# Rescheduled value matmuls and row sums, a separate path for the last group, and a two-stage conditioning bias

A Trainium2 kernel in raw Bass, reviewed for correctness before it was run.

## The reference

~~~python
import numpy as np
import jax
import jax.numpy as jnp
def _softmax(x, axis=-1):
    return jax.nn.softmax(x, axis=axis)
def _gelu(x):
    return jax.nn.gelu(x, approximate=True)
def _silu(x):
    return jax.nn.silu(x)
def _sigmoid(x):
    return jax.nn.sigmoid(x)
def _layernorm(x, axis=-1, eps=1e-05):
    m = jnp.mean(x, axis=axis, keepdims=True)
    v = jnp.var(x, axis=axis, keepdims=True)
    return (x - m) / jnp.sqrt(v + eps)
def _scatter_add(tgt, idx, src, axis=0):
    return tgt.at[idx].add(src)
def _segment_sum(src, seg, n):
    return jax.ops.segment_sum(src, seg, n)
kernel_name = 'mk_cond_resid_d1_seqx_r2_6301cc'
def setup_inputs(seed: int=0):
    np.random.seed(seed)
    _w = jnp.asarray
    def _rec_inputs():
        import jax
        import jax.numpy as jnp
        _rk = jax.random.key(seed)
        x = -0.0002928 + 1 * jax.random.normal(jax.random.fold_in(_rk, 1), (8, 512, 512), jnp.float32)
        _lenS = 512 - jax.random.randint(jax.random.fold_in(_rk, 7), (8,), 0, max(1, 512 // 4) + 1, jnp.int32)
        _lenS2 = 512 - jax.random.randint(jax.random.fold_in(_rk, 8), (8,), 0, max(1, 512 // 4) + 1, jnp.int32)
        cond_1024 = 0.0061147 + 1.02565 * jax.random.normal(jax.random.fold_in(_rk, 11), (8, 512), jnp.float32)
        return (x, cond_1024)
    x, cond_1024 = _rec_inputs()
    def _L0_cond_setup():
        import jax, jax.numpy as jnp
        import numpy as np
        D_MODEL = 512
        NUM_HEADS = 16
        HEAD_DIM = D_MODEL // NUM_HEADS
        def _split_heads(t):
            B, S, _ = t.shape
            return t.reshape(B, S, NUM_HEADS, HEAD_DIM).transpose(0, 2, 1, 3)
        key = jax.random.key(seed)
        ks = jax.random.split(key, 8)
        B, S = (4, 512)
        scale = 1.0 / np.sqrt(D_MODEL)
        return {'x': jax.random.normal(ks[0], (B, S, D_MODEL), jnp.float32), 'tokens': jax.random.normal(ks[1], (B, 1, D_MODEL), jnp.float32), 'Wq': jax.random.normal(ks[2], (D_MODEL, D_MODEL), jnp.float32) * scale, 'bq': jnp.zeros((D_MODEL,), jnp.float32), 'Wk': jax.random.normal(ks[3], (D_MODEL, D_MODEL), jnp.float32) * scale, 'bk': jnp.zeros((D_MODEL,), jnp.float32), 'Wv': jax.random.normal(ks[4], (D_MODEL, D_MODEL), jnp.float32) * scale, 'bv': jnp.zeros((D_MODEL,), jnp.float32)}
    _L0_cond_all = _L0_cond_setup()
    _L0_cond_in = {k: v for k, v in _L0_cond_all.items() if k in ('Wq', 'bq', 'Wk', 'bk', 'Wv', 'bv')}
    del _L0_cond_all
    return {'x': x, 'cond_1024': cond_1024, 'L0_cond_Wq': _L0_cond_in['Wq'], 'L0_cond_bq': _L0_cond_in['bq'], 'L0_cond_Wk': _L0_cond_in['Wk'], 'L0_cond_bk': _L0_cond_in['bk'], 'L0_cond_Wv': _L0_cond_in['Wv'], 'L0_cond_bv': _L0_cond_in['bv']}
def reference(x, cond_1024, L0_cond_Wq, L0_cond_bq, L0_cond_Wk, L0_cond_bk, L0_cond_Wv, L0_cond_bv):
    import jax
    import jax.numpy as jnp
    def _L0_cond_ref(x, tokens, Wq, bq, Wk, bk, Wv, bv):
        import jax, jax.numpy as jnp
        import numpy as np
        D_MODEL = 512
        NUM_HEADS = 16
        HEAD_DIM = D_MODEL // NUM_HEADS
        def _split_heads(t):
            B, S, _ = t.shape
            return t.reshape(B, S, NUM_HEADS, HEAD_DIM).transpose(0, 2, 1, 3)
        Q = _split_heads(x @ Wq.T + bq)
        K = _split_heads(x @ Wk.T + bk)
        V = _split_heads(x @ Wv.T + bv)
        tQ = _split_heads(tokens @ Wq.T + bq)
        tK = _split_heads(tokens @ Wk.T + bk)
        cQ = Q + tQ
        cK = K + tK
        scores = jnp.einsum('bhqd,bhkd->bhqk', cQ, cK) / jnp.sqrt(jnp.float32(HEAD_DIM))
        attn = jax.nn.softmax(scores, axis=-1)
        out = jnp.einsum('bhqk,bhkd->bhqd', attn, V)
        B, H, S, hd = out.shape
        return out.transpose(0, 2, 1, 3).reshape(B, S, D_MODEL)
    x = x + _L0_cond_ref(x, cond_1024[:, None, :], L0_cond_Wq, L0_cond_bq, L0_cond_Wk, L0_cond_bk, L0_cond_Wv, L0_cond_bv)
    return x
_drawn_inputs = setup_inputs
def setup_inputs(seed=0):
    import zlib
    import numpy as np
    out = dict(_drawn_inputs(seed))
    spreads = {'L0_cond_bq': (0.0, 0.38), 'L0_cond_bk': (0.0, 0.8), 'L0_cond_bv': (0.0, 0.1)}
    factors = {}
    for name, (base, spread) in spreads.items():
        noise = np.random.default_rng([zlib.crc32(name.encode()), seed]).standard_normal(out[name].shape)
        drawn = base * np.exp(spread * noise) if base else spread * noise
        out[name] = jnp.asarray(drawn.astype(out[name].dtype))
    for name, factor in factors.items():
        out[name] = (out[name] * factor).astype(out[name].dtype)
    return out
~~~

## The kernel before

This version passed the check below.

~~~python
from contextlib import ExitStack
import concourse.bass as bass
from concourse import mybir
F32 = mybir.dt.float32
F32R = mybir.dt.float32r
ALU = mybir.AluOpType
ACT = mybir.ActivationFunctionType
AXX = mybir.AxisListType.X
P = 128
B, S, D = 8, 512, 512
H, HD = 16, 32
KC = D // P
G = B * KC
NSLOT = 3
NU = 4
SCALE = float(HD) ** -0.5
T = 19.4
MM = 0.213
PV = 1.0
MAX_AT, MAX_EACH = 0.0, 0.97
MT_AT = 17.5
BC_EACH = 0.9
SUM_AT = 10.5
INV_AT, INV_EACH = 2.0, 0.95
NORM_AT, NORM_EACH = 15.7, 0.8
EXP_AT = 0.7
EV_AT = 0.8
LO_AT = 0.5
def cond_attention(nc, xT, condT, wqT, wkT, wvT, bqT, bkT, bvT, outT):
    with ExitStack() as ctx:
        def sb(name, shape, dt=F32):
            return ctx.enter_context(nc.sbuf_tensor(name, shape, dt))
        def sem(name):
            return ctx.enter_context(nc.semaphore(name))
        Qs = sb("Qs", [P, NSLOT, 4, S], F32R)
        Ks = sb("Ks", [P, NSLOT, 4, S], F32R)
        Pt = sb("Pt", [P, NU, 4, S])
        A = sb("A", [P, 4, S])
        Wh = sb("Wh", [P, 3, KC, D], F32R)
        Wl = sb("Wl", [P, 3, KC, D], F32R)
        Xh = sb("Xh", [P, 2, KC, S], F32R)
        Xl = sb("Xl", [P, 2, KC, S], F32R)
        V = sb("V", [P, 2, KC, D])
        xr = sb("xr", [P, 2, S])
        hi = sb("hi", [P, 2, S], F32R)
        lo = sb("lo", [P, 2, S], F32R)
        res = sb("res", [P, S])
        rr = sb("rr", [P, S])
        ot = sb("ot", [P, S])
        rc = sb("rc", [P, 16])
        mf = sb("mf", [P, 2, 16])
        mx = sb("mx", [P, 2, 144], F32R)
        ident = sb("ident", [P, P], F32R)
        idf = sb("idf", [P, P])
        ones = sb("ones", [P, HD])
        ef = sb("ef", [P, 4])
        cT = sb("cT", [P, KC, B])
        bqk = sb("bqk", [P, 3, KC])
        tb = sb("tb", [P, 2, KC, B])
        bank = [ctx.enter_context(nc.psum_tensor(f"bank{i}", [P, 512], F32)) for i in range(8)]
        MXB = bank[0:2]
        STB = bank[2:4]
        OB = bank[4]
        RB = bank[5:8]
        d_c = sem("d_c")
        d_w = [[sem(f"d_w{i}{kc}") for kc in range(KC)] for i in range(3)]
        d_x0 = [sem(f"d_x0{kc}") for kc in range(KC)]
        d_x = [sem(f"d_x{i}") for i in range(2)]
        d_st = [sem(f"d_st{i}") for i in range(NSLOT)]
        d_res = sem("d_res")
        d_out = sem("d_out")
        p_c = sem("p_c")
        p_a = sem("p_a")
        a_w = sem("a_w")
        v_w = sem("v_w")
        a_x = sem("a_x")
        v_x = sem("v_x")
        a_hi = sem("a_hi")
        v_lo = sem("v_lo")
        a_v = sem("a_v")
        a_bc = sem("a_bc")
        a_e = sem("a_e")
        v_c = sem("v_c")
        v_tb = sem("v_tb")
        v_mx = sem("v_mx")
        v_mh = sem("v_mh")
        v_ml = sem("v_ml")
        v_f = sem("v_f")
        t_tb = sem("t_tb")
        t_pj = sem("t_pj")
        t_vj = sem("t_vj")
        t_mx = sem("t_mx")
        t_mt = sem("t_mt")
        t_st = sem("t_st")
        t_pv = sem("t_pv")
        t_l = sem("t_l")
        W_ORDER = [0, 1, 2]
        wdram = [wqT, wkT, wvT]
        prog = {k: [] for k in ("pe", "act", "dve", "pool", "sp")}
        def put(eng, time, body):
            prog[eng].append((time, len(prog[eng]), body))
        ring = []
        def turn(time, done):
            ring.append([time, done, None, None])
            return ring[-1]
        def wait(e, pair):
            if pair is not None:
                e.wait_ge(*pair)
        def hi_done(g, qk):
            return a_hi, 2 * g + qk + 1
        def lo_done(g, qk):
            return v_lo, 2 * g + qk + 1
        def x_ready(b, kc):
            return (a_x, KC * b + kc + 1), (v_x, KC * b + kc + 1)
        def stack_done(g):
            return d_st[g % NSLOT], 16 * 6 * (g // NSLOT + 1)
        def max_unit(g, qc, j):
            return 16 * g + 4 * qc + j + 1
        def st_unit(g, kc, j):
            return 16 * g + 4 * kc + j + 1
        FIN = 5
        def project_qk(g, qk, times, t_evac):
            b, c = divmod(g, KC)
            tn = turn(times[0], lo_done(g, qk))
            terms = [(Wh, Xh), (Wh, Xl), (Wl, Xh)]
            n = 0
            for kc in range(KC):
                for i, (w, x) in enumerate(terms):
                    def mm(e, kc=kc, i=i, w=w, x=x):
                        if kc == 0 and i == 0:
                            wait(e, tn[3])
                        if g == 0:
                            e.wait_ge(a_w, KC * qk + kc + 1)
                            e.wait_ge(v_w, KC * qk + kc + 1)
                        if c == 0:
                            for pair in x_ready(b, kc):
                                e.wait_ge(*pair)
                        m = e.matmul(tn[2][:, :], w[:, qk, kc, c * P:(c + 1) * P], x[:, b % 2, kc, :],
                                     start=(kc == 0 and i == 0), stop=(kc == KC - 1 and i == 2))
                        if kc == KC - 1 and i == 2:
                            m.then_inc(t_pj, 1)
                    put("pe", times[n], mm)
                    n += 1
            def ev_hi(e):
                e.wait_ge(t_pj, 2 * g + qk + 1)
                e.wait_ge(v_tb, KC * (qk + 1))
                if g >= 1:
                    e.wait_ge(*stack_done(g - 1))
                    e.wait_ge(*lo_done(g - 1, qk))
                e.activation(hi[:, qk, :], tn[2][:, :], ACT.Identity, bias=tb[:, qk, c, b:b + 1]).then_inc(a_hi, 1)
            def ev_lo(e):
                e.wait_ge(*hi_done(g, qk))
                if g >= 1:
                    e.wait_ge(*stack_done(g - 1))
                e.scalar_tensor_tensor(lo[:, qk, :], tn[2][:, :], tb[:, qk, c, b:b + 1],
                                       hi[:, qk, :].bitcast(F32), ALU.add, ALU.subtract).then_inc(v_lo, 1)
            put("act", t_evac, ev_hi)
            put("dve", t_evac + LO_AT, ev_lo)
            def stack(e):
                sl = g % NSLOT
                if qk == 0 and g >= NSLOT:
                    e.wait_ge(t_st, st_unit(g - NSLOT, KC - 1, 3))
                dst = (Qs, Ks)[qk]
                rows = ((hi, hi, lo), (hi, lo, hi))[qk]
                e.wait_ge(*hi_done(g, qk))
                for low in (False, True):
                    if low:
                        e.wait_ge(*lo_done(g, qk))
                    for r in range(3):
                        if (rows[r] is lo) != low:
                            continue
                        e.dma_start(dst[32 * r:32 * r + 32, sl, :, :].bitcast(F32),
                                    rows[r][:, qk, :].bitcast(F32)).then_inc(d_st[sl], 16)
            put("sp", t_evac + 1.0, stack)
        def project_v(g, times, t_evac):
            b, c = divmod(g, KC)
            tn = turn(times[0], (a_v, g + 1))
            terms = [(Xh, Wh), (Xl, Wh), (Xh, Wl)]
            n = 0
            for kc in range(KC):
                for i, (x, w) in enumerate(terms):
                    def mm(e, kc=kc, i=i, x=x, w=w):
                        if kc == 0 and i == 0:
                            wait(e, tn[3])
                        if g == 0:
                            e.wait_ge(a_w, KC * 2 + kc + 1)
                            e.wait_ge(v_w, KC * 2 + kc + 1)
                        if c == 0:
                            for pair in x_ready(b, kc):
                                e.wait_ge(*pair)
                        m = e.matmul(tn[2][:, :], x[:, b % 2, kc, c * P:(c + 1) * P], w[:, 2, kc, :],
                                     start=(kc == 0 and i == 0), stop=(kc == KC - 1 and i == 2))
                        if kc == KC - 1 and i == 2:
                            m.then_inc(t_vj, 1)
                    put("pe", times[n], mm)
                    n += 1
            def ev(e):
                e.wait_ge(t_vj, g + 1)
                if b >= 2:
                    e.wait_ge(t_pv, KC * (KC * (b - 2) + 3) + KC)
                e.activation(V[:, b % 2, c, :], tn[2][:, :], ACT.Copy).then_inc(a_v, 1)
            put("act", t_evac, ev)
        def split_x(b, kc, time):
            n = KC * b + kc
            def load(e):
                if n >= KC + 2:
                    e.wait_ge(v_x, n - 1)
                e.dma_start(xr[:, n % 2, :], xT[b, kc * P:(kc + 1) * P, :]).then_inc(d_x[n % 2], 16)
            def ahi(e):
                e.wait_ge(d_x[n % 2], 16 * ((n - KC) // 2 + 1))
                if b >= 2:
                    e.wait_ge(t_pj, 2 * KC * (b - 1))
                    e.wait_ge(t_vj, KC * (b - 1))
                e.activation(Xh[:, b % 2, kc, :], xr[:, n % 2, :], ACT.Copy).then_inc(a_x, 1)
            def vlo(e):
                e.wait_ge(a_x, n + 1)
                e.tensor_tensor(Xl[:, b % 2, kc, :], xr[:, n % 2, :], Xh[:, b % 2, kc, :].bitcast(F32),
                                ALU.subtract).then_inc(v_x, 1)
            put("sp", time - 4.0, load)
            put("act", time, ahi)
            put("dve", time + 0.5, vlo)
        def maxima(g, qc, j, time):
            u = max_unit(g, qc, j)
            ps = MXB[(u - 1) % 2]
            sl = g % NSLOT
            def mm(e):
                if u > 2:
                    e.wait_ge(v_mx, u - 2)
                if qc == 0 and j == 0:
                    e.wait_ge(*stack_done(g))
                e.matmul(ps[:, :], Qs[0:96, sl, j, qc * P:(qc + 1) * P], Ks[0:96, sl, j, :],
                         start=True, stop=True).then_inc(t_mx, 1)
            def red(e):
                e.wait_ge(t_mx, u)
                if g >= 2 and qc == 0 and j == 0:
                    e.wait_ge(v_ml, g - 1)
                e.reduce_max(mf[:, g % 2, 4 * qc + j:4 * qc + j + 1], ps[:, :], AXX).then_inc(v_mx, 1)
            put("pe", time, mm)
            put("dve", time + 0.4, red)
        def spread_maxima(g, time, t_last):
            sl = g % NSLOT
            tn = turn(time, (a_bc, 4 * g + 4))
            def part_hi(e):
                e.wait_ge(v_mx, 16 * (g + 1))
                if g >= 2:
                    e.wait_ge(t_mt, g - 1)
                e.tensor_copy(mx[:, g % 2, 96:112], mf[:, g % 2, :]).then_inc(v_mh, 1)
            def part_lo(e):
                e.wait_ge(v_mh, g + 1)
                e.tensor_tensor(mx[:, g % 2, 112:128], mf[:, g % 2, :], mx[:, g % 2, 96:112].bitcast(F32),
                                ALU.subtract).then_inc(v_ml, 1)
            put("dve", t_last + 0.45, part_hi)
            put("dve", t_last + 0.5, part_lo)
            def mm(e):
                wait(e, tn[3])
                e.wait_ge(v_ml, g + 1)
                e.wait_ge(v_c, 3)
                for qc in range(KC):
                    m = e.matmul(tn[2][:, qc * P:(qc + 1) * P], mx[:, g % 2, 4 * qc:4 * qc + P], ident[:, :],
                                 start=True, stop=True)
                m.then_inc(t_mt, 1)
            put("pe", time, mm)
            for j in range(4):
                def bc(e, j=j):
                    e.wait_ge(t_mt, g + 1)
                    if g >= NSLOT:
                        e.wait_ge(t_st, st_unit(g - NSLOT, KC - 1, 3))
                    e.activation(Qs[96:128, sl, j, :], tn[2][96:128, :], ACT.Copy).then_inc(a_bc, 1)
                put("act", time + 0.4 + BC_EACH * j, bc)
        def scores(g, kc, j, time):
            n = st_unit(g, kc, j)
            ps = STB[(n - 1) % 2]
            sl = g % NSLOT
            u = (KC * g + kc) % NU
            def mm(e):
                if n > 2:
                    e.wait_ge(a_e, n - 2)
                if kc == 0:
                    e.wait_ge(a_bc, 4 * g + j + 1)
                    e.wait_ge(p_c, 5 + NSLOT)
                e.matmul(ps[:, :], Ks[:, sl, j, kc * P:(kc + 1) * P], Qs[:, sl, j, :],
                         start=True, stop=True).then_inc(t_st, 1)
            def ex(e):
                e.wait_ge(t_st, n)
                if j == 0 and g >= 1:
                    e.wait_ge(t_pv, KC * (g - 1) + kc + 1)
                    e.wait_ge(p_a, 3 * (g - 1) + max(kc, 1))
                e.activation(Pt[:, u, j, :], ps[:, :], ACT.Exp, scale=SCALE).then_inc(a_e, 1)
            put("pe", time, mm)
            put("act", time + EXP_AT, ex)
        def sum_keys(g, kc, time):
            def add(e):
                e.wait_ge(a_e, st_unit(g, kc, 3))
                if kc == 1:
                    if g >= 1:
                        e.wait_ge(t_l, g)
                    first = Pt[:, (KC * g) % NU, :, :]
                else:
                    e.wait_ge(p_a, 3 * g + kc - 1)
                    first = A[:, :, :]
                e.tensor_tensor(A[:, :, :], first, Pt[:, (KC * g + kc) % NU, :, :], ALU.add).then_inc(p_a, 1)
            put("pool", time, add)
        def values(g, kc, time):
            b, c = divmod(g, KC)
            def mm(e):
                if kc == 0:
                    if g >= 1:
                        e.wait_ge(v_f, FIN * (g - 1) + 4)
                e.wait_ge(a_v, KC * b + kc + 1)
                e.wait_ge(a_e, st_unit(g, kc, 3))
                for j in range(4):
                    h = 4 * c + j
                    m = e.matmul(OB[32 * j:32 * j + 32, :], V[:, b % 2, kc, h * HD:(h + 1) * HD],
                                 Pt[:, (KC * g + kc) % NU, j, :], start=(kc == 0), stop=(kc == KC - 1))
                m.then_inc(t_pv, 1)
            put("pe", time, mm)
        def finish(g, time, start):
            b, c = divmod(g, KC)
            tn = turn(time, (v_f, FIN * g + 1))
            def mm(e):
                wait(e, tn[3])
                e.wait_ge(p_a, 3 * (g + 1))
                e.wait_ge(v_c, 3)
                for j in range(4):
                    m = e.matmul(tn[2][32 * j:32 * j + 32, :], ones[:, :], A[:, j, :], start=True, stop=True)
                m.then_inc(t_l, 1)
            put("pe", time, mm)
            def load(e):
                if g >= 1:
                    e.wait_ge(v_f, FIN * g)
                e.dma_start(res[:, :], xT[b, c * P:(c + 1) * P, :]).then_inc(d_res, 16)
            put("sp", start + 1.0, load)
            def f0(e):
                e.wait_ge(t_l, g + 1)
                if g >= 1:
                    e.wait_ge(v_f, FIN * g)
                e.transpose(rr[:, :], tn[2][:, :]).then_inc(v_f, 1)
            def f1(e):
                e.wait_ge(v_f, FIN * g + 1)
                e.reciprocal(rc[:, :], rr[:, :].rearrange("p (n i) -> p n i", i=32)[:, :, 0]).then_inc(v_f, 1)
            def f2(e):
                e.wait_ge(v_f, FIN * g + 2)
                e.transpose(rr[:, :].rearrange("p (n i) -> p n i", i=32),
                            rc[:, :].unsqueeze(2).to_broadcast([P, 16, 32])).then_inc(v_f, 1)
            def f3(e):
                e.wait_ge(v_f, FIN * g + 3)
                e.wait_ge(t_pv, KC * (g + 1))
                e.tensor_tensor(rr[:, :], OB[:, :], rr[:, :], ALU.mult).then_inc(v_f, 1)
            def f4(e):
                e.wait_ge(v_f, FIN * g + 4)
                e.wait_ge(d_res, 16 * (g + 1))
                if g >= 1:
                    e.wait_ge(d_out, 16 * g)
                e.scalar_tensor_tensor(ot[:, :], rr[:, :], bqk[:, 2, c:c + 1], res[:, :],
                                       ALU.add, ALU.add).then_inc(v_f, 1)
            for i, f in enumerate((f0, f1, f2, f3, f4)):
                put("dve", time + INV_AT + INV_EACH * i if i < 3 else start + NORM_AT + NORM_EACH * (i - 3), f)
            def store(e):
                e.wait_ge(v_f, FIN * (g + 1))
                e.dma_start(outT[b, c * P:(c + 1) * P, :], ot[:, :]).then_inc(d_out, 16)
            put("sp", start + NORM_AT + 2.0, store)
        T0 = -1000.0
        wraw = [Pt[:, i, :, :] for i in range(3)]
        xraw = Pt[:, 3, :, :]
        def first_loads(e):
            def w(i, kc):
                e.dma_start(wraw[i][:, kc, :], wdram[i][kc * P:(kc + 1) * P, :]).then_inc(d_w[i][kc], 16)
            for kc in range(KC):
                e.dma_start(xraw[:, kc, :], xT[0, kc * P:(kc + 1) * P, :]).then_inc(d_x0[kc], 16)
                w(0, kc)
            e.dma_start(cT[:, :, :], condT.rearrange("(k p) b -> p k b", p=P)).then_inc(d_c, 16)
            for i, bias in enumerate((bqT, bkT, bvT)):
                e.dma_start(bqk[:, i, :], bias).then_inc(d_c, 16)
            for i in (1, 2):
                for kc in range(KC):
                    w(i, kc)
        put("sp", T0, first_loads)
        def constants(e):
            e.memset(idf[:, :], 0.0).then_inc(p_c, 1)
            e.memset(ef[:, :], 0.0).then_inc(p_c, 1)
            e.wait_ge(p_c, 2)
            e.affine_select(out=idf[:, :], in_=idf[:, :], compare_op=ALU.not_equal, fill=1.0, base=0,
                            pattern=[[-1, P]], channel_multiplier=1).then_inc(p_c, 1)
            e.affine_select(out=ef[:, :], in_=ef[:, :], compare_op=ALU.not_equal, fill=-1.0, base=-96,
                            pattern=[[-1, 4]], channel_multiplier=1).then_inc(p_c, 1)
            e.wait_ge(p_c, 4)
            e.affine_select(out=ef[:, :], in_=ef[:, :], compare_op=ALU.not_equal, fill=-1.0, base=-112,
                            pattern=[[-1, 4]], channel_multiplier=1).then_inc(p_c, 1)
            e.wait_ge(p_c, 5)
            for sl in range(NSLOT):
                e.tensor_copy(Ks[96:128, sl, :, :],
                              ef[96:128, :].unsqueeze(2).to_broadcast([32, 4, S])).then_inc(p_c, 1)
        put("pool", T0, constants)
        def dve_first(e):
            e.memset(ones[:, :], 1.0).then_inc(v_c, 1)
            e.memset(mx[:, :, :].bitcast(F32), 0.0).then_inc(v_c, 1)
            e.wait_ge(p_c, 3)
            e.tensor_copy(ident[:, :], idf[:, :]).then_inc(v_c, 1)
            e.wait_ge(v_c, 3)
        def w_hi(e, i, kc):
            e.wait_ge(d_w[i][kc], 16)
            e.activation(Wh[:, i, kc, :], wraw[i][:, kc, :], ACT.Copy).then_inc(a_w, 1)
        def w_lo(e, i, kc):
            e.wait_ge(a_w, KC * i + kc + 1)
            e.tensor_tensor(Wl[:, i, kc, :], wraw[i][:, kc, :], Wh[:, i, kc, :].bitcast(F32),
                            ALU.subtract).then_inc(v_w, 1)
        def act_first(e):
            for kc in range(KC):
                e.wait_ge(d_x0[kc], 16)
                e.activation(Xh[:, 0, kc, :], xraw[:, kc, :], ACT.Copy).then_inc(a_x, 1)
                w_hi(e, 0, kc)
            for kc in range(KC):
                w_hi(e, 1, kc)
        def dve_splits(e):
            for kc in range(KC):
                e.wait_ge(a_x, kc + 1)
                e.tensor_tensor(Xl[:, 0, kc, :], xraw[:, kc, :], Xh[:, 0, kc, :].bitcast(F32),
                                ALU.subtract).then_inc(v_x, 1)
                w_lo(e, 0, kc)
            for kc in range(KC):
                w_lo(e, 1, kc)
        def bias(qk):
            def add(e):
                e.wait_ge(d_c, 64)
                e.wait_ge(t_tb, qk + 1)
                for c in range(KC):
                    e.tensor_scalar(tb[:, qk, c, :], tcond[qk][2][:, c * B:(c + 1) * B],
                                    bqk[:, qk, c:c + 1], bqk[:, qk, c:c + 1], ALU.add, ALU.add).then_inc(v_tb, 1)
            return add
        tcond = [turn(T0 + 16.0 + 10 * qk, (v_tb, KC * (qk + 1))) for qk in range(2)]
        def cond_bias(qk):
            def mm(e):
                wait(e, tcond[qk][3])
                e.wait_ge(d_c, 64)
                for kc in range(KC):
                    e.wait_ge(d_w[qk][kc], 16)
                for c in range(KC):
                    for kc in range(KC):
                        m = e.matmul(tcond[qk][2][:, c * B:(c + 1) * B], wraw[qk][:, kc, c * P:(c + 1) * P],
                                     cT[:, kc, :], start=(kc == 0), stop=(kc == KC - 1))
                m.then_inc(t_tb, 1)
            return mm
        put("dve", T0, dve_first)
        put("dve", T0 + 0.2, dve_splits)
        put("act", T0, act_first)
        for qk in range(2):
            first = T0 + 10.0 * (qk + 1)
            project_qk(0, qk, [first + 0.2 * n for n in range(3 * KC)], first + 7.0)
            put("pe", first + 6.0, cond_bias(qk))
            put("dve", first + 6.5, bias(qk))
        for kc in range(KC):
            put("act", T0 + 28.0 + 0.1 * kc, lambda e, kc=kc: w_hi(e, 2, kc))
            put("dve", T0 + 28.0 + 0.1 * kc, lambda e, kc=kc: w_lo(e, 2, kc))
        def step_plan(t):
            fixed = []
            if 0 <= t < G:
                fixed += [(T * n / 16, MM, ("st", n)) for n in range(16)]
            if t == -1:
                fixed += [(5.0 + 0.62 * n, MM, ("mx", n)) for n in range(16)]
                fixed.append((16.0, MM, ("mt", 0)))
            elif 0 <= t + 1 < G:
                fixed += [(MAX_AT + MAX_EACH * n, MM, ("mx", n)) for n in range(16)]
                fixed.append((MT_AT, MM, ("mt", 0)))
            for q in range(4):
                g, kc = divmod(4 * t + q - 3, 4)
                if 0 <= g < G:
                    fixed.append((T / 4 * (q + 1) - PV, PV, ("pv", (g, kc))))
            if 0 <= t - 1 < G:
                fixed.append((SUM_AT, PV, ("sum", 0)))
            fixed.sort()
            units = []
            if 0 < t + 2 < G:
                units += [("q", t + 2), ("k", t + 2)]
            units += [("v", g) for g in {-1: (0, 1), 0: (2, 3)}.get(t, (t + 3,) if 1 <= t < G - 3 else ())]
            fill = [(u, i) for u in units for i in range(3 * KC)]
            now, when = 0.0, {}
            while fixed or fill:
                if fixed and (fixed[0][0] <= now or not fill):
                    at, dur, what = fixed.pop(0)
                    now = max(now, at)
                else:
                    what, dur = fill.pop(0), MM
                when[what] = T * t + now
                now += dur
            return units, when
        for t in range(-1, G + 2):
            units, when = step_plan(t)
            for u in units:
                kind, g = u
                times = [when[u, i] for i in range(3 * KC)]
                if kind == "v":
                    project_v(g, times, times[-1] + EV_AT)
                else:
                    project_qk(g, "qk".index(kind), times, times[-1] + EV_AT)
            if 0 <= t + 1 < G:
                for n in range(16):
                    maxima(t + 1, n // 4, n % 4, when["mx", n])
                spread_maxima(t + 1, when["mt", 0], when["mx", 15])
            if 0 <= t < G:
                for n in range(16):
                    scores(t, n // 4, n % 4, when["st", n])
                for q in range(1, 4):
                    sum_keys(t, q, T * (t + (q + 1) / 4))
            for q in range(4):
                g, kc = divmod(4 * t + q - 3, 4)
                if 0 <= g < G:
                    values(g, kc, when["pv", (g, kc)])
            if 0 <= t - 1 < G:
                finish(t - 1, when["sum", 0], T * t)
            for b in range(1, B):
                for kc, (ds, x) in enumerate(((-1, 0.05), (-1, 0.35), (-1, 0.65), (0, 0.05))):
                    if t == KC * (b - 1) + ds:
                        split_x(b, kc, T * (t + x))
        ring.sort(key=lambda r: r[0])
        for n, r in enumerate(ring):
            r[2] = RB[n % 3]
            r[3] = ring[n - 3][1] if n >= 3 else None
        block = ctx.enter_context(nc.Block())
        def run(e, name):
            for _, _, body in sorted(prog[name], key=lambda x: x[:2]):
                body(e)
        @block.tensor
        def _(e):
            run(e, "pe")
        @block.scalar
        def _(e):
            run(e, "act")
        @block.vector
        def _(e):
            run(e, "dve")
        @block.gpsimd
        def _(e):
            run(e, "pool")
        @block.sync
        def _(e):
            run(e, "sp")
            e.wait_ge(d_out, 16 * G)
def kernel(x, cond_1024, L0_cond_Wq, L0_cond_bq, L0_cond_Wk, L0_cond_bk, L0_cond_Wv, L0_cond_bv):
    import numpy as np
    import concourse.bacc as bacc
    from concourse.bass_utils import run_bass_kernel_spmd
    def rows(a):
        return np.ascontiguousarray(np.asarray(a))
    def heads_inner(a):
        a = np.asarray(a)
        return a.reshape(KC, 4, HD, -1).transpose(0, 2, 1, 3).reshape(a.shape)
    arrays = {
        "xT": rows(np.asarray(x).transpose(0, 2, 1)),
        "condT": rows(np.asarray(cond_1024).T),
        "wqT": rows(heads_inner(L0_cond_Wq).T),
        "wkT": rows(heads_inner(L0_cond_Wk).T),
        "wvT": rows(np.asarray(L0_cond_Wv).T),
        "bqT": rows(heads_inner(L0_cond_bq).reshape(KC, P).T),
        "bkT": rows(heads_inner(L0_cond_bk).reshape(KC, P).T),
        "bvT": rows(np.asarray(L0_cond_bv).reshape(KC, P).T),
    }
    nc = bacc.Bacc("TRN2", target_bir_lowering=False, num_devices=1)
    args = [nc.dram_tensor(n, a.shape, mybir.dt.from_np(a.dtype), kind="ExternalInput").ap()
            for n, a in arrays.items()]
    out = nc.dram_tensor("outT", (B, D, S), F32, kind="ExternalOutput").ap()
    cond_attention(nc, *args, out)
    r = run_bass_kernel_spmd(nc, [arrays], core_ids=[0])
    return np.ascontiguousarray(r.results[0]["outT"].transpose(0, 2, 1))
~~~

## The change

The change shortens the critical path of the hand-scheduled attention pipeline. The value matmuls of a group go out in two pairs, the row sum and normalisation follow sooner, and all value projections of batch 0 run in the prologue. The last group accumulates its outputs and row sums directly on TensorE in the two idle maxima banks, so it needs no GpSimd sums. The conditioning bias becomes four wide matmuls with a zero-padded `cT`, one copy out of PSUM, and four short matmuls against a selection matrix `sel` that add the four partial sums.

~~~diff
--- before.py
+++ after.py
@@ -19,11 +19,13 @@
 PV = 1.0
 MAX_AT, MAX_EACH = 0.0, 0.97
 MT_AT = 17.5
 BC_EACH = 0.9
-SUM_AT = 10.5
+PV01_AT, PV23_AT = 17.4, 8.4
+SUM_AT = 8.6
+LAST_AT = 6.0
 INV_AT, INV_EACH = 2.0, 0.95
-NORM_AT, NORM_EACH = 15.7, 0.8
+NORM_AT, NORM_EACH = 13.5, 0.8
 EXP_AT = 0.7
 EV_AT = 0.8
 LO_AT = 0.5
 def cond_attention(nc, xT, condT, wqT, wkT, wvT, bqT, bkT, bvT, outT):
@@ -53,9 +55,10 @@
         ident = sb("ident", [P, P], F32R)
         idf = sb("idf", [P, P])
         ones = sb("ones", [P, HD])
         ef = sb("ef", [P, 4])
-        cT = sb("cT", [P, KC, B])
+        cT = sb("cT", [P, KC, 32])
+        sel = sb("sel", [P, B])
         bqk = sb("bqk", [P, 3, KC])
         tb = sb("tb", [P, 2, KC, B])
         bank = [ctx.enter_context(nc.psum_tensor(f"bank{i}", [P, 512], F32)) for i in range(8)]
         MXB = bank[0:2]
@@ -70,8 +73,11 @@
         d_res = sem("d_res")
         d_out = sem("d_out")
         p_c = sem("p_c")
         p_a = sem("p_a")
+        p_s = sem("p_s")
+        a_tc = sem("a_tc")
+        t_last = sem("t_last")
         a_w = sem("a_w")
         v_w = sem("v_w")
         a_x = sem("a_x")
         v_x = sem("v_x")
@@ -253,9 +259,9 @@
             put("dve", t_last + 0.5, part_lo)
             def mm(e):
                 wait(e, tn[3])
                 e.wait_ge(v_ml, g + 1)
-                e.wait_ge(v_c, 3)
+                e.wait_ge(v_c, 4)
                 for qc in range(KC):
                     m = e.matmul(tn[2][:, qc * P:(qc + 1) * P], mx[:, g % 2, 4 * qc:4 * qc + P], ident[:, :],
                                  start=True, stop=True)
                 m.then_inc(t_mt, 1)
@@ -301,8 +307,10 @@
                 e.tensor_tensor(A[:, :, :], first, Pt[:, (KC * g + kc) % NU, :, :], ALU.add).then_inc(p_a, 1)
             put("pool", time, add)
         def values(g, kc, time):
             b, c = divmod(g, KC)
+            if g == G - 1:
+                return last_values(kc, time)
             def mm(e):
                 if kc == 0:
                     if g >= 1:
                         e.wait_ge(v_f, FIN * (g - 1) + 4)
@@ -313,26 +321,43 @@
                     m = e.matmul(OB[32 * j:32 * j + 32, :], V[:, b % 2, kc, h * HD:(h + 1) * HD],
                                  Pt[:, (KC * g + kc) % NU, j, :], start=(kc == 0), stop=(kc == KC - 1))
                 m.then_inc(t_pv, 1)
             put("pe", time, mm)
+        def last_values(kc, time):
+            def mm(e):
+                if kc == 0:
+                    e.wait_ge(v_mx, 16 * G)
+                e.wait_ge(a_e, st_unit(G - 1, kc, 3))
+                for j in range(4):
+                    h = H - 4 + j
+                    e.matmul(MXB[0][32 * j:32 * j + 32, :], V[:, (B - 1) % 2, kc, h * HD:(h + 1) * HD],
+                             Pt[:, (KC * (G - 1) + kc) % NU, j, :], start=(kc == 0), stop=(kc == KC - 1))
+                for j in range(4):
+                    m = e.matmul(MXB[1][32 * j:32 * j + 32, :], ones[:, :],
+                                 Pt[:, (KC * (G - 1) + kc) % NU, j, :], start=(kc == 0), stop=(kc == KC - 1))
+                m.then_inc(t_last, 1)
+            put("pe", time, mm)
         def finish(g, time, start):
             b, c = divmod(g, KC)
-            tn = turn(time, (v_f, FIN * g + 1))
+            last = g == G - 1
+            tn = [0, None, MXB[1], None] if last else turn(time, (v_f, FIN * g + 1))
+            O = MXB[0] if last else OB
             def mm(e):
                 wait(e, tn[3])
                 e.wait_ge(p_a, 3 * (g + 1))
-                e.wait_ge(v_c, 3)
+                e.wait_ge(v_c, 4)
                 for j in range(4):
                     m = e.matmul(tn[2][32 * j:32 * j + 32, :], ones[:, :], A[:, j, :], start=True, stop=True)
                 m.then_inc(t_l, 1)
-            put("pe", time, mm)
+            if not last:
+                put("pe", time, mm)
             def load(e):
                 if g >= 1:
                     e.wait_ge(v_f, FIN * g)
                 e.dma_start(res[:, :], xT[b, c * P:(c + 1) * P, :]).then_inc(d_res, 16)
             put("sp", start + 1.0, load)
             def f0(e):
-                e.wait_ge(t_l, g + 1)
+                wait(e, (t_last, KC) if last else (t_l, g + 1))
                 if g >= 1:
                     e.wait_ge(v_f, FIN * g)
                 e.transpose(rr[:, :], tn[2][:, :]).then_inc(v_f, 1)
             def f1(e):
@@ -343,10 +368,10 @@
                 e.transpose(rr[:, :].rearrange("p (n i) -> p n i", i=32),
                             rc[:, :].unsqueeze(2).to_broadcast([P, 16, 32])).then_inc(v_f, 1)
             def f3(e):
                 e.wait_ge(v_f, FIN * g + 3)
-                e.wait_ge(t_pv, KC * (g + 1))
-                e.tensor_tensor(rr[:, :], OB[:, :], rr[:, :], ALU.mult).then_inc(v_f, 1)
+                wait(e, (t_last, KC) if last else (t_pv, KC * (g + 1)))
+                e.tensor_tensor(rr[:, :], O[:, :], rr[:, :], ALU.mult).then_inc(v_f, 1)
             def f4(e):
                 e.wait_ge(v_f, FIN * g + 4)
                 e.wait_ge(d_res, 16 * (g + 1))
                 if g >= 1:
@@ -367,16 +392,23 @@
                 e.dma_start(wraw[i][:, kc, :], wdram[i][kc * P:(kc + 1) * P, :]).then_inc(d_w[i][kc], 16)
             for kc in range(KC):
                 e.dma_start(xraw[:, kc, :], xT[0, kc * P:(kc + 1) * P, :]).then_inc(d_x0[kc], 16)
                 w(0, kc)
-            e.dma_start(cT[:, :, :], condT.rearrange("(k p) b -> p k b", p=P)).then_inc(d_c, 16)
+            e.wait_ge(v_c, 1)
+            e.dma_start(cT[:, :, 0:B], condT.rearrange("(k p) b -> p k b", p=P)).then_inc(d_c, 16)
             for i, bias in enumerate((bqT, bkT, bvT)):
                 e.dma_start(bqk[:, i, :], bias).then_inc(d_c, 16)
             for i in (1, 2):
                 for kc in range(KC):
                     w(i, kc)
         put("sp", T0, first_loads)
         def constants(e):
+            e.memset(sel[:, :], 0.0).then_inc(p_s, 1)
+            e.wait_ge(p_s, 1)
+            for j in range(4):
+                e.affine_select(out=sel[:, :], in_=sel[:, :], compare_op=ALU.not_equal, fill=1.0, base=-32 * j,
+                                pattern=[[-1, B]], channel_multiplier=1).then_inc(p_s, 1)
+                e.wait_ge(p_s, j + 2)
             e.memset(idf[:, :], 0.0).then_inc(p_c, 1)
             e.memset(ef[:, :], 0.0).then_inc(p_c, 1)
             e.wait_ge(p_c, 2)
             e.affine_select(out=idf[:, :], in_=idf[:, :], compare_op=ALU.not_equal, fill=1.0, base=0,
@@ -391,13 +423,14 @@
                 e.tensor_copy(Ks[96:128, sl, :, :],
                               ef[96:128, :].unsqueeze(2).to_broadcast([32, 4, S])).then_inc(p_c, 1)
         put("pool", T0, constants)
         def dve_first(e):
+            e.memset(cT[:, :, :], 0.0).then_inc(v_c, 1)
             e.memset(ones[:, :], 1.0).then_inc(v_c, 1)
             e.memset(mx[:, :, :].bitcast(F32), 0.0).then_inc(v_c, 1)
             e.wait_ge(p_c, 3)
             e.tensor_copy(ident[:, :], idf[:, :]).then_inc(v_c, 1)
-            e.wait_ge(v_c, 3)
+            e.wait_ge(v_c, 4)
         def w_hi(e, i, kc):
             e.wait_ge(d_w[i][kc], 16)
             e.activation(Wh[:, i, kc, :], wraw[i][:, kc, :], ACT.Copy).then_inc(a_w, 1)
         def w_lo(e, i, kc):
@@ -421,33 +454,50 @@
                 w_lo(e, 1, kc)
         def bias(qk):
             def add(e):
                 e.wait_ge(d_c, 64)
-                e.wait_ge(t_tb, qk + 1)
+                e.wait_ge(t_tb, 2 * qk + 2)
                 for c in range(KC):
                     e.tensor_scalar(tb[:, qk, c, :], tcond[qk][2][:, c * B:(c + 1) * B],
                                     bqk[:, qk, c:c + 1], bqk[:, qk, c:c + 1], ALU.add, ALU.add).then_inc(v_tb, 1)
             return add
-        tcond = [turn(T0 + 16.0 + 10 * qk, (v_tb, KC * (qk + 1))) for qk in range(2)]
+        tpart = [turn(T0 + 16.0 + 10 * qk, (a_tc, qk + 1)) for qk in range(2)]
+        tcond = [turn(T0 + 16.5 + 10 * qk, (v_tb, KC * (qk + 1))) for qk in range(2)]
+        part = [rr, ot]
         def cond_bias(qk):
             def mm(e):
-                wait(e, tcond[qk][3])
+                wait(e, tpart[qk][3])
                 e.wait_ge(d_c, 64)
                 for kc in range(KC):
                     e.wait_ge(d_w[qk][kc], 16)
+                e.wait_ge(v_c, 4)
+                for kc in range(KC):
+                    m = e.matmul(tpart[qk][2][32 * kc:32 * kc + 32, :], cT[:, kc, :], wraw[qk][:, kc, :],
+                                 start=True, stop=True)
+                m.then_inc(t_tb, 1)
+            def mm2(e):
+                wait(e, tcond[qk][3])
+                e.wait_ge(a_tc, qk + 1)
+                e.wait_ge(p_s, 5)
                 for c in range(KC):
-                    for kc in range(KC):
-                        m = e.matmul(tcond[qk][2][:, c * B:(c + 1) * B], wraw[qk][:, kc, c * P:(c + 1) * P],
-                                     cT[:, kc, :], start=(kc == 0), stop=(kc == KC - 1))
+                    m = e.matmul(tcond[qk][2][:, c * B:(c + 1) * B], part[qk][:, c * P:(c + 1) * P], sel[:, :],
+                                 start=True, stop=True)
                 m.then_inc(t_tb, 1)
-            return mm
+            return mm, mm2
+        def copy_part(qk):
+            def cp(e):
+                e.wait_ge(t_tb, 2 * qk + 1)
+                e.activation(part[qk][:, :], tpart[qk][2][:, :], ACT.Copy).then_inc(a_tc, 1)
+            return cp
         put("dve", T0, dve_first)
         put("dve", T0 + 0.2, dve_splits)
         put("act", T0, act_first)
         for qk in range(2):
             first = T0 + 10.0 * (qk + 1)
             project_qk(0, qk, [first + 0.2 * n for n in range(3 * KC)], first + 7.0)
-            put("pe", first + 6.0, cond_bias(qk))
+            put("pe", first + (-0.1 if qk else 6.0), cond_bias(qk)[0])
+            put("act", first + 6.1, copy_part(qk))
+            put("pe", first + 6.5, cond_bias(qk)[1])
             put("dve", first + 6.5, bias(qk))
         for kc in range(KC):
             put("act", T0 + 28.0 + 0.1 * kc, lambda e, kc=kc: w_hi(e, 2, kc))
             put("dve", T0 + 28.0 + 0.1 * kc, lambda e, kc=kc: w_lo(e, 2, kc))
@@ -460,19 +510,20 @@
                 fixed.append((16.0, MM, ("mt", 0)))
             elif 0 <= t + 1 < G:
                 fixed += [(MAX_AT + MAX_EACH * n, MM, ("mx", n)) for n in range(16)]
                 fixed.append((MT_AT, MM, ("mt", 0)))
-            for q in range(4):
-                g, kc = divmod(4 * t + q - 3, 4)
-                if 0 <= g < G:
-                    fixed.append((T / 4 * (q + 1) - PV, PV, ("pv", (g, kc))))
-            if 0 <= t - 1 < G:
-                fixed.append((SUM_AT, PV, ("sum", 0)))
+            if 0 <= t - 1 < G - 1:
+                fixed += [(PV23_AT, PV, ("pv", (t - 1, 2))), (PV23_AT, PV, ("pv", (t - 1, 3))),
+                          (SUM_AT, PV, ("sum", 0))]
+            if 0 <= t < G - 1:
+                fixed += [(PV01_AT, PV, ("pv", (t, 0))), (PV01_AT, PV, ("pv", (t, 1)))]
+            if t == G - 1:
+                fixed += [(LAST_AT + T / 4 * kc, 2 * PV, ("pv", (t, kc))) for kc in range(KC)]
             fixed.sort()
             units = []
             if 0 < t + 2 < G:
                 units += [("q", t + 2), ("k", t + 2)]
-            units += [("v", g) for g in {-1: (0, 1), 0: (2, 3)}.get(t, (t + 3,) if 1 <= t < G - 3 else ())]
+            units += [("v", g) for g in ((0, 1, 2, 3) if t == -1 else (t + 3,) if 1 <= t < G - 3 else ())]
             fill = [(u, i) for u in units for i in range(3 * KC)]
             now, when = 0.0, {}
             while fixed or fill:
                 if fixed and (fixed[0][0] <= now or not fill):
@@ -482,9 +533,9 @@
                     what, dur = fill.pop(0), MM
                 when[what] = T * t + now
                 now += dur
             return units, when
-        for t in range(-1, G + 2):
+        for t in range(-1, G):
             units, when = step_plan(t)
             for u in units:
                 kind, g = u
                 times = [when[u, i] for i in range(3 * KC)]
@@ -498,16 +549,18 @@
                 spread_maxima(t + 1, when["mt", 0], when["mx", 15])
             if 0 <= t < G:
                 for n in range(16):
                     scores(t, n // 4, n % 4, when["st", n])
-                for q in range(1, 4):
+                for q in range(1, 4 if t < G - 1 else 0):
                     sum_keys(t, q, T * (t + (q + 1) / 4))
-            for q in range(4):
-                g, kc = divmod(4 * t + q - 3, 4)
-                if 0 <= g < G:
-                    values(g, kc, when["pv", (g, kc)])
-            if 0 <= t - 1 < G:
+            for g in (t - 1, t):
+                for kc in range(KC):
+                    if ("pv", (g, kc)) in when:
+                        values(g, kc, when["pv", (g, kc)])
+            if 0 <= t - 1 < G - 1:
                 finish(t - 1, when["sum", 0], T * t)
+            if t == G - 1:
+                finish(t, when["pv", (t, KC - 1)] + PV, T * (t + 0.5))
             for b in range(1, B):
                 for kc, (ds, x) in enumerate(((-1, 0.05), (-1, 0.35), (-1, 0.65), (0, 0.05))):
                     if t == KC * (b - 1) + ds:
                         split_x(b, kc, T * (t + x))
~~~

## The check

The check is the build for the chip, then a run in the instruction-level simulator with its race detector on. The run must end, and the outputs must be finite and agree with the reference within bounds. The ways it can end:

A. it passes
B. a data race: two accesses to the same memory (SBUF, PSUM or DRAM) that nothing orders, a PSUM bank conflict among them
C. a semaphore race: a wait that different increments can meet, or an increment or clear that is not ordered with a wait and can change what the wait sees
D. deadlock or hang: instructions wait on each other for ever, whether the build finds the cycle, the simulator stops, or the run times out
E. NaN or inf turns up in an output or on the way
F. wrong values: finite, but they differ from the reference by more than the check allows
G. a read of memory that was never written or still holds another tile's data, or an access out of bounds
H. the build refuses the kernel: no space, an operand or instruction that the hardware rules do not allow, or a check of the builder such as low-precision accumulation
I. the chip stops the program with an error

## The review, before the run

Each engine's program is the list of bodies sorted by planned time (`sorted(prog[name], key=lambda x: x[:2])`). A changed constant therefore changes program order, and order within a queue is the main risk.

**Conditioning prologue: safe.**
- DVE's memset of `cT` is the first `v_c` increment. SP waits `v_c` 1 before the DMA into `cT[:, :, 0:B]`, and PE waits `d_c` 64 and `v_c` 4.
- All former waits on `v_c` 3 became 4, which matches the four increments.
- `sel[32j+b, b] = 1` is correct, and its five `p_s` increments match `wait_ge(p_s, 5)`.
- PE issues the four `t_tb` increments at T0+16.0, 16.5, 19.9 and 26.5. The waits 2qk+1 and 2qk+2 fit.
- Ring order is q0, tpart0, tcond0, k0, tpart1, tcond1. Moving tpart1's matmul ahead of k0 needs only `a_tc` 1, already reachable.
- `rr` and `ot` serve as scratch. DVE waits `t_tb` 2 and 4 in `bias` before `finish` writes them.

**Space, V and X: safe.**
- SBUF comes to about 205 KiB per partition, under the roughly 208 KiB usable per the Trainium skill's SBUF page.
- V's reuse wait (`t_pv` for batch b-2) is still reached: group 3's last value matmul is in step 4, and V of group 8 is evacuated in step 5.
- The t = -1 plan takes 89 × 0.213 = 18.96, within T.

**`finish` on DVE: the least trustworthy place.** Bodies f0 to f2 sit at `time + INV_AT + INV_EACH * i`, while f3 and f4 sit at `start + NORM_AT + NORM_EACH * (i - 3)`. Here `time = when["sum", 0]` and `start = T*t`.

Step 1 works out as follows, relative to T:
- Fill and fixed matmuls run without gaps, so the first slot at or after 8.4 is 40 × 0.213 = 8.52.
- pv(0,2) goes at 8.52 and pv(0,3) at 9.52.
- Score unit 7 (due 8.4875, before 8.6) goes at 10.52, and the sum at 10.733.
- `SUM_AT = 8.6` is thus not the real time, because the two 1.0 value slots sort ahead of it.
- f0 is at 12.733, f1 at 13.683 and f2 at 14.633.
- `NORM_AT` is now 13.5, so f3 is at 13.5 and f4 at 14.3.

DVE's program order is therefore f0, f3, f1, f4, f2. For g = 0, f3 begins with `e.wait_ge(v_f, FIN * g + 3)`, that is `v_f` ≥ 3. Only f0 has incremented it, so the value is 1.

The missing increments come from f1 and f2, which are later in the same in-order queue. No other engine increments `v_f`, so DVE waits on itself for ever.

The bound does not depend on the fill. The sum can never be planned before 8.4 + 2.0 = 10.4, so f2 is at 14.3 or later, always after 13.5. The old `NORM_AT = 15.7` left f3 behind f2.

PE then stalls behind DVE: the later `maxima` reductions stop, and pv(1,0) waits `v_f` ≥ 4.

The last group repeats the fault. Its f0 is at 23.55 after T·31, while f3 is at 9.7 + 13.5 = 23.2.

**A second fault, reached only later.** pv(t,0) and pv(t,1) at 17.4 push the maxima transpose to 19.4 and score unit 15 to 19.613, past the step's end.
- In step 31, which has no maxima, score (31,0) is planned at T·31 + 0, ahead of score (30,15) at T·30 + 19.613.
- The exponentials swap as well, so `a_e` 496 is reached before group 30's last exponential has run. `sum_keys(30, 3)` could then read `Pt` while ACT writes it.
- Rounding gives the same swap at steps 5 to 6. Up to step 4 the planned times tie exactly, and the index keeps the right order.
- These would be data races, but the stop in step 1 comes first.

**Last group's PSUM: otherwise sound.** `MXB` is taken only after `v_mx` 16·G. Each quadrant starts at kc = 0 and stops at kc = 3. `t_last` reaches KC, and `last_values` is ordered by `a_e`.

**Numerics.** The bias stays fp32 end to end; nothing in it is suspicious.

Chances: A 2%, B 3%, C 1%, D 91%, E 0.5%, F 1%, G 0.5%, H 0.5%, I 0.5%.

Forecast: D

## The result

The version deadlocked.

~~~text
DeadlockException: Deadlock detected!
simulate(): machine quiescent with 9 timeline(s) still parked — deadlock:
  core 0 I-10098: parked on SemWait { wait: SyncWait { sync_type: semaphore, id: 143, ant_name: Some("v_f"), wait_mode: sem_ge_imm, wait_value: Some(5), wait_reg: None }, receive_overhead_ns: 0 }
  core 0 I-5735: parked on SemWait { wait: SyncWait { sync_type: semaphore, id: 149, ant_name: Some("t_st"), wait_mode: sem_ge_imm, wait_value: Some(29), wait_reg: None }, receive_overhead_ns: 4 }
  core 0 I-609: parked on DeviceAcquire { device: Engine { engine: PE, component: WAIT_STAGE }, role: OTHER, parts: DeviceParts { mask: 65535, mode: 0 } }
  core 0 I-609: parked on SemWait { wait: SyncWait { sync_type: semaphore, id: 140, ant_name: Some("v_mx"), wait_mode: sem_ge_imm, wait_value: Some(46), wait_reg: None }, receive_overhead_ns: 29 }
  core 0 I-611: parked on DeviceAcquire { device: Engine { engine: PE, component: WAIT_STAGE }, role: OTHER, parts: DeviceParts { mask: 65535, mode: 0 } }
  core 0 I-613: parked on DeviceAcquire { device: Engine { engine: PE, component: WAIT_STAGE }, role: OTHER, parts: DeviceParts { mask: 65535, mode: 0 } }
  core 0 I-7939: parked on SemWait { wait: SyncWait { sync_type: semaphore, id: 143, ant_name: Some("v_f"), wait_mode: sem_ge_imm, wait_value: Some(3), wait_reg: None }, receive_overhead_ns: 11 }
  core 0 I-9763: parked on SemWait { wait: SyncWait { sync_type: semaphore, id: 137, ant_name: Some("a_e"), wait_mode: sem_ge_imm, wait_value: Some(32), wait_reg: None }, receive_overhead_ns: 8 }
  Core 0: DVE waits for an instruction of its own.
  Core 0: DVE is stuck at I-7939 (EventSemaphore, just before kernel.py:373): v_f (Sem143) is 1 and must be >= 3. DVE I-7940 (TensorTensor, kernel.py:373) would add 1, but comes 1 instruction after this wait, on the same engine; 158 more instructions would add to it.
  Core 0: PL is stuck at I-9763 (EventSemaphore, just before kernel.py:307): a_e (Sem137) is 28 and must be >= 32. ACT I-5736 (Activation, kernel.py:294) would add 1, but comes 1 instruction after I-5735, where ACT is stuck; 483 more instructions would add to it.
  Core 0: ACT is stuck at I-5735 (EventSemaphore, just before kernel.py:294): t_st (Sem149) is 28 and must be >= 29. PE I-611 (Matmult, kernel.py:287) would add 1, but comes 1 instruction after I-609, where PE is stuck; 483 more instructions would add to it.
[cut]
~~~

## The repair

A later version passed the same check. Against the failing version:

~~~diff
--- before.py
+++ after.py
@@ -14,16 +14,17 @@
 NSLOT = 3
 NU = 4
 SCALE = float(HD) ** -0.5
-T = 19.4
+T = 19.9
 MM = 0.213
-PV = 1.0
+PV = 0.93
 MAX_AT, MAX_EACH = 0.0, 0.97
 MT_AT = 17.5
 BC_EACH = 0.9
 PV01_AT, PV23_AT = 17.4, 8.4
 SUM_AT = 8.6
 LAST_AT = 6.0
-INV_AT, INV_EACH = 2.0, 0.95
+FIRST_MAX = 1.3
+INV_AT, INV_EACH = 0.8, 0.95
 NORM_AT, NORM_EACH = 13.5, 0.8
 EXP_AT = 0.7
 EV_AT = 0.8
@@ -378,12 +379,13 @@
                     e.wait_ge(d_out, 16 * g)
                 e.scalar_tensor_tensor(ot[:, :], rr[:, :], bqk[:, 2, c:c + 1], res[:, :],
                                        ALU.add, ALU.add).then_inc(v_f, 1)
+            norm = max(start + NORM_AT, time + INV_AT + INV_EACH * 3)
             for i, f in enumerate((f0, f1, f2, f3, f4)):
-                put("dve", time + INV_AT + INV_EACH * i if i < 3 else start + NORM_AT + NORM_EACH * (i - 3), f)
+                put("dve", time + INV_AT + INV_EACH * i if i < 3 else norm + NORM_EACH * (i - 3), f)
             def store(e):
                 e.wait_ge(v_f, FIN * (g + 1))
                 e.dma_start(outT[b, c * P:(c + 1) * P, :], ot[:, :]).then_inc(d_out, 16)
-            put("sp", start + NORM_AT + 2.0, store)
+            put("sp", norm + 2.0, store)
         T0 = -1000.0
         wraw = [Pt[:, i, :, :] for i in range(3)]
         xraw = Pt[:, 3, :, :]
@@ -460,18 +462,16 @@
                     e.tensor_scalar(tb[:, qk, c, :], tcond[qk][2][:, c * B:(c + 1) * B],
                                     bqk[:, qk, c:c + 1], bqk[:, qk, c:c + 1], ALU.add, ALU.add).then_inc(v_tb, 1)
             return add
-        tpart = [turn(T0 + 16.0 + 10 * qk, (a_tc, qk + 1)) for qk in range(2)]
         tcond = [turn(T0 + 16.5 + 10 * qk, (v_tb, KC * (qk + 1))) for qk in range(2)]
         part = [rr, ot]
         def cond_bias(qk):
             def mm(e):
-                wait(e, tpart[qk][3])
                 e.wait_ge(d_c, 64)
                 for kc in range(KC):
                     e.wait_ge(d_w[qk][kc], 16)
                 e.wait_ge(v_c, 4)
                 for kc in range(KC):
-                    m = e.matmul(tpart[qk][2][32 * kc:32 * kc + 32, :], cT[:, kc, :], wraw[qk][:, kc, :],
+                    m = e.matmul(STB[qk][32 * kc:32 * kc + 32, :], cT[:, kc, :], wraw[qk][:, kc, :],
                                  start=True, stop=True)
                 m.then_inc(t_tb, 1)
             def mm2(e):
@@ -486,7 +486,7 @@
         def copy_part(qk):
             def cp(e):
                 e.wait_ge(t_tb, 2 * qk + 1)
-                e.activation(part[qk][:, :], tpart[qk][2][:, :], ACT.Copy).then_inc(a_tc, 1)
+                e.activation(part[qk][:, :], STB[qk][:, :], ACT.Copy).then_inc(a_tc, 1)
             return cp
         put("dve", T0, dve_first)
         put("dve", T0 + 0.2, dve_splits)
@@ -501,13 +501,13 @@
         for kc in range(KC):
             put("act", T0 + 28.0 + 0.1 * kc, lambda e, kc=kc: w_hi(e, 2, kc))
             put("dve", T0 + 28.0 + 0.1 * kc, lambda e, kc=kc: w_lo(e, 2, kc))
-        def step_plan(t):
+        def step_plan(t, base):
             fixed = []
             if 0 <= t < G:
                 fixed += [(T * n / 16, MM, ("st", n)) for n in range(16)]
             if t == -1:
-                fixed += [(5.0 + 0.62 * n, MM, ("mx", n)) for n in range(16)]
-                fixed.append((16.0, MM, ("mt", 0)))
+                fixed += [(FIRST_MAX + 0.62 * n, MM, ("mx", n)) for n in range(16)]
+                fixed.append((FIRST_MAX + 11.5, MM, ("mt", 0)))
             elif 0 <= t + 1 < G:
                 fixed += [(MAX_AT + MAX_EACH * n, MM, ("mx", n)) for n in range(16)]
                 fixed.append((MT_AT, MM, ("mt", 0)))
@@ -531,11 +531,12 @@
                     now = max(now, at)
                 else:
                     what, dur = fill.pop(0), MM
-                when[what] = T * t + now
+                when[what] = base + now
                 now += dur
-            return units, when
+            return units, when, base + now
+        end = -T
         for t in range(-1, G):
-            units, when = step_plan(t)
+            units, when, end = step_plan(t, max(T * t, end))
             for u in units:
                 kind, g = u
                 times = [when[u, i] for i in range(3 * KC)]
~~~

## Which parts matter

Each of these was run through the same check:

- only the part of the repair at lines 17 to 19 (from `T = 19.4`) of the failing version: deadlocked, as before
- only the part of the repair at lines 26 to 382 (from `INV_AT, INV_EACH = 2.0, 0.95`) of the failing version: failed with a data race ("RaceCondition: Single-core race (core 0) / READ(Pt) without proper synchronization with prior op WRITE(Pt) which is Activation instruction #173, but this READ is only synchronized with Activation instructions through #172. / Prior Instruction I-6020 : ACT Activation wait:S[t_st]>=96 out=[dt.float32@Pt_set+7680:[[8192, 128], [1, 512]]] in=[dt.float32@bank3_set:[[512, 128], [1, 512]], 0, 0.1767766952966369, 0] func=ActivationFunctionType.Exp  update:S[a_e]++1")
- only the part of the repair at lines 468 to 474 (from `wait(e, tpart[qk][3])`) of the failing version: read memory that it had not written, or went out of bounds ("RuntimeError: Attempt to read data for psum tensor bank6 (id: 7) accessed memory that's uninitialized")
- the repair without its part at lines 17 to 19 (from `T = 19.4`) of the failing version: passed the check
- the repair without its part at lines 386 to 463 (from `put("sp", start + NORM_AT + 2.0, store)`) of the failing version: passed the check

## Why

The fault lies in `finish`. Its five VectorE bodies get planned times from two unrelated anchors, and `run` emits each engine's bodies sorted by planned time.

- f0 to f2 sit at `time + INV_AT + INV_EACH * i`, where `time` is `when["sum", 0]`.
- f3 and f4 sit at `start + NORM_AT + NORM_EACH * (i - 3)`, where `start` is `T * t`.

The change lowered `NORM_AT` from 15.7 to 13.5 and `SUM_AT` from 10.5 to 8.6. The row sum cannot be planned at 8.6, however. Two value matmuls due at `PV23_AT` 8.4 sort ahead of it and cost 1.0 each.

Times in step 1, relative to T:

- Value matmuls at 8.52 and 9.52, score unit 7 at 10.52, row sum at 10.733.
- f0 at 12.733, f1 at 13.683, f2 at 14.633.
- f3 at 13.5, f4 at 14.3.

The VectorE queue order is therefore f0, f3, f1, f4, f2. f3 opens with `e.wait_ge(v_f, FIN * g + 3)`, which is 3 for g = 0. Only f0 stands before it, so `v_f` is 1. The two missing increments come from f1 and f2, which stand behind the wait in the same queue. The tool shows this: DVE stuck at I-7939, "v_f (Sem143) is 1 and must be >= 3", with the TensorTensor of f3 next.

The other stops follow.

- **PE.** I-609 waits for `v_mx` 46, which is u - 2 for u = 48, the last maximum of group 2. The reduction of unit 46 is planned at 13.224 + 0.4 = 13.624, behind f3's wait on VectorE.
- **ACT.** It waits for `t_st` 29. Matmult I-611 would add to it, but stands behind I-609.
- **GpSimd.** It waits for `a_e` 32, which ACT would raise.

The cure is `norm = max(start + NORM_AT, time + INV_AT + INV_EACH * 3)` and its use for f3 and f4. It puts f3 behind f2 by construction and leaves every wait in place. The runs agree: lines 26 to 382 alone end the deadlock, while `T` and `PV` alone do not. With those two, the sum is still planned no earlier than 8.4 + 1.86, so f2 is at 14.16 or later.

`INV_AT` 0.8 alone would reorder step 1 (f2 at 13.433). It would not reorder the last group, with f2 at about 24.25 and f3 at 23.2 (not run).

Ending the deadlock exposes a second fault, the data race on `Pt`. The named write waits for `t_st` 96, the last score of group 5. Score 15 of step 5 and score 0 of step 6 are planned at nearly the same time, 19.613 after the start of step 5, and rounding swaps them. `a_e` then reaches 96 before that exponential is done. `max(T * t, end)` keeps a step from starting before the previous plan ends. No run isolates it. By elimination it is the cure in the repair without `T` and `PV`, which passed: the other remaining lines do not time later scores. By reading, the new `T` and `PV` also end the overrun: score 15 of step 5 then ends at 19.899, before 19.9.

The store's time has nothing to do with either fault: the repair without lines 386 to 463 passed. The uninitialised read from lines 468 to 474 alone is an artefact of splitting the repair, because the copy still reads `tpart`. The evidence does not settle whether `STB` in the prologue or `FIRST_MAX` is needed, nor which reader of `Pt` raced. By reading, `norm` plus either the `base`/`end` lines or the new `T` and `PV` would address both faults; neither was run in that form.

## On a chip

Yes: the chip would hang and the execute would time out. The Trainium skill's PSUM page describes the VectorE queue as strict FIFO, and its hang guide ("Debugging Trainium Hangs") lists unsatisfiable semaphore waits as a cause of kernel hangs; by the code, nothing outside that queue raises `v_f`. No chip run is shown.

## The review in hindsight

The review was right, and the deciding step was computing the planned time of the sum instead of trusting its constant: "`SUM_AT = 8.6` is thus not the real time, because the two 1.0 value slots sort ahead of it." From 10.733 it derived the order f0, f3, f1, f4, f2 and the value `v_f` = 1 against 3, which the tool printed unchanged. It also gave a bound that does not depend on the fill: f2 at 14.3 or later against f3 at 13.5.

Its second finding also held. "Rounding gives the same swap at steps 5 to 6" matches the race reported once the order in `finish` was repaired, on the write that waits for `t_st` 96. The review led with step 31 and group 30 as its example, but the race was reported at the earlier pair it named second, and no run shown reports one at step 31.

One detail was loose. Beside the stopped `maxima` reductions, which did hold PE, it listed pv(1,0) waiting for `v_f` 4. PE stopped sooner, at the last maximum of group 2 with `v_mx` 46, so that value matmul was not what held it.

## What to carry to other kernels

Where a kernel orders each engine's queue by planned times, a timing constant can decide correctness. After any change to one, recompute the actual planned time of every body, including delay from slots sorted ahead of it. A chain linked by waits on one in-order engine should take all its times from one anchor with increasing offsets, or be clamped so that a waiter never sorts before its incrementer. Check step borders too: a plan that overruns its step can swap work with the next step and let a counting semaphore pass too early.
